# A change to a kernel

A Trainium2 kernel in raw Bass. Each change is traced through the code before it is run; then its result is given, and at the end why.

## The inputs

From the reference program:

~~~python
kernel_name = 'mk_gnn_resnorm_d4_gnn_r64_a3d272'
~~~

The reference program's inputs, by name, type and shape:

~~~text
x: float32 [50000, 256]
src: int32 [25000]
dst: int32 [25000]
L0_gnn_W0_n2e: float32 [256, 256]
L0_gnn_W0_e2n: float32 [256, 256]
L0_gnn_W1_n2e: float32 [256, 256]
L0_gnn_W1_e2n: float32 [256, 256]
L1_gnn_W1: float32 [256, 256]
L1_gnn_att_src1: float32 [4, 64]
L1_gnn_att_dst1: float32 [4, 64]
L1_gnn_b1: float32 [256]
L1_gnn_W2: float32 [256, 256]
L1_gnn_att_src2: float32 [4, 64]
L1_gnn_att_dst2: float32 [4, 64]
L1_gnn_b2: float32 [256]
L2_gnn_W: float32 [256, 256]
L2_gnn_b: float32 [256]
L2_gnn_gamma: float32 [256]
L2_gnn_beta: float32 [256]
L3_gnn_W1: float32 [256, 256]
L3_gnn_a1_src: float32 [4, 64]
L3_gnn_a1_dst: float32 [4, 64]
L3_gnn_b1: float32 [256]
L3_gnn_ln_g: float32 [256]
L3_gnn_ln_b: float32 [256]
L3_gnn_W2: float32 [256, 256]
L3_gnn_a2_src: float32 [1, 256]
L3_gnn_a2_dst: float32 [1, 256]
L3_gnn_b2: float32 [256]
~~~

## The kernel

This version passes the check below. Parts that the changes do not touch are left out, as marked.

~~~python
from contextlib import ExitStack
import concourse.bass as bass
from concourse import mybir
F32 = mybir.dt.float32
B16 = mybir.dt.bfloat16
I32 = mybir.dt.int32
ALU = mybir.AluOpType
ACT = mybir.ActivationFunctionType
AX_X = mybir.AxisListType.X
P = 128
N = 50000
E = 25000
D = 256
KC = D // P
J = 4
# ... lines 16 to 25 left out
C = -(-E // P)
# ... lines 27 to 36 left out
PC = P * C
NR = 2 * PC
TR = C // J
XW = 2 * RW
HEADS = 4
GATHERS = 2
PW = NPAD // P
# ... lines 44 to 49 stand in the diff
assert CLEARS * P * CLEAR == NPAD
assert NPAD - N >= 2 * P and PC == LROWS * LW and TAILP * J + TAIL0 == N
assert N == 2 * E and C == TR * J
LATE = 8
ORDER = [(1, 0)]
for _t in range(TR - 1):
    ORDER.append((0, _t))
    if _t % 6 != 5:
        ORDER.append((1, sum(r for r, _ in ORDER)))
ORDER += [(1, t) for t in range(TR - LATE, TR)] + [(0, TR - 1)]
assert sorted(ORDER) == [(r, t) for r in range(2) for t in range(TR)] and len(ORDER) % 2 == 0
def tiles_in_front(front, late, gaps=0):
    order, mid = [(1, t) for t in range(front)], TR - front - late
    for t in range(TR - 1):
        order.append((0, t))
        if -(-(t + 1) * mid // (TR - 1)) > -(-t * mid // (TR - 1)):
            order.append((1, sum(r for r, _ in order)))
    return order + [(1, t) for t in range(TR - late, TR)] + [None] * gaps + [(0, TR - 1)]
# ... lines 68 to 70 left out
for _t in range(0, TR - 1, 2):
    LAST += [(0, _t), (0, _t + 1), None]
LAST += [(1, t) for t in range(MOVED + 2, TR)] + [(0, TR - 1)]
assert MOVED % 2 == 0 and (TR - MOVED + TR) % 2 == 0
# ... lines 75 to 99 left out
class Links:
    def __init__(self, sem):
        self.sem, self.k = sem, 0
    def link(self, ins):
        ins.then_inc(self.sem, 1)
# ... lines 105 to 120 left out
class Scope:
# ... lines 122 to 132 left out
    def sb(self, name, shape, dt=F32):
        return self.ctx.enter_context(self.nc.sbuf_tensor(f"{self.tag}_{name}", shape, dt))
    def ps(self, name, shape, dt=F32):
        return self.ctx.enter_context(self.nc.psum_tensor(f"{self.tag}_{name}", shape, dt))
    def sem(self, name):
        self.used.append(self.ctx.enter_context(self.nc.semaphore(f"{self.tag}_{name}")))
        return self.used[-1]
    def pool_sem(self, S, name):
        return S["scope"].ctx.enter_context(self.nc.semaphore(f"{self.tag}_{name}"))
# ... lines 142 to 145 left out
def clear_rows(eng, table, zero, n, sem):
    eng.dma_start(table.rearrange("(p r) c -> p r c", p=P)[:, n * CLEAR:(n + 1) * CLEAR, :], zero[:]).then_inc(sem, 16)
def copy_rows(eng, table, x, n, sem):
    if n == TAILN:
        eng.dma_start(table[TAIL0:N, :].rearrange("(p j) w -> p (j w)", j=J), x[TAIL0:N, :].rearrange("(p j) w -> p (j w)", j=J)).then_inc(sem, 16)
    else:
        eng.dma_start(table[n * BLK:(n + 1) * BLK, :].rearrange("(p j) w -> p (j w)", j=J),
                      x[n * BLK:(n + 1) * BLK, :].rearrange("(p j) w -> p (j w)", j=J)).then_inc(sem, 16)
def clear_spare_rows(eng, table, zero, sem):
    spare = NPAD - 2 * P
    eng.dma_start(table[spare:NPAD, :].rearrange("(p j) w -> p j w", j=2), zero[:, 0:2, 0:D]).then_inc(sem, 16)
    eng.dma_start(table[N:N + P, :], zero[:, 0, 0:D]).then_inc(sem, 16)
def tile_rows(table, region, t):
    return table[region * PC:(region + 1) * PC, :].rearrange("(p l) w -> p l w", l=C)[:, J * t:J * (t + 1), :]
def halves(table, which):
    return table.rearrange("(r k) w -> r k w", k=2)[:, which, :]
# ... lines 162 to 165 left out
def setup_phase(nc, S, V, A, T, early):
    with Scope(nc, "su") as s:
# ... lines 168 to 233 left out
        with s.block() as block:
# ... lines 235 to 268 left out
            def _(pool):
                pool.iota(pos[:], [[1, C]], base=0, channel_multiplier=C).then_inc(s_iota, 1)
                pool.iota(iota32[:], [[1, LW]], base=0, channel_multiplier=0).then_inc(s_iota, 1)
# ... lines 272 to 285 left out
                g, s_g = early
                limit = pool.to_reg(N - 1)
                pool.wait_ge(s_src, 32)
                for b in range(len(s_g)):
                    for j in range(J):
                        col = J * b + j
                        pool.indirect_dma_start(out=g[:, col, :], out_offset=None, in_=A["x"],
                                                in_offset=bass.IndirectOffsetOnAxis(ap=S["src32"][:, col:col + 1], axis=0),
                                                bounds_check=limit, oob_is_err=False).then_inc(s_g[b], 16)
# ... lines 295 to 320 left out
            def _(dve):
# ... lines 322 to 361 left out
                dve.tensor_scalar(diag[:, 0, :], S["ident"][:], df[:, 0:1], None, ALU.mult)
                dve.tensor_scalar(diag[:, 1, :], S["ident"][:], df[:, C - 1:C], None, ALU.mult)
# ... lines 364 to 488 left out
                for n in range(3):
# ... lines 490 to 494 left out
                    if n == 0:
                        dve.tensor_scalar(digits[:], digit[:], S["ident"][:, 0:1], None, ALU.mult)
                    else:
                        dve.scalar_tensor_tensor(digits[:], digit[:], S["ident"][:, n:n + 1], digits[:], ALU.mult, ALU.add)
# ... lines 499 to 505 left out
class Homes:
    BITS = (PW - 1).bit_length()
    ROWS = -(-(PW + LW - 1) // LW)
    def __init__(self, S, V, T, s, sums):
        self.S, self.V, self.T, self.sums = S, V, T, sums
        self.lk = Links(s.sem("home_steps"))
        self.raw = s.sb("raw", [P, PW], I32)
        self.row, self.has, self.bare, self.rank, self.over, self.gap, self.home = (
# ... lines 514 to 516 left out
        self.list = s.sb("hlist", [P, self.ROWS, LW])
        self.before = s.sb("before", [P, 1])
        self.first = s.sb("first", [P, 2], I32)
        self.index = s.sb("hindex", [P, self.ROWS], I32)
        self.off = s.sb("hoff", [P, LW.bit_length() - 1], I32)
# ... lines 522 to 526 left out
        self.s_ls = s.pool_sem(S, "list_rows_gathered")
# ... lines 528 to 535 left out
    def gpsimd(self, pool):
        pool.wait_ge(self.s_ix, 1)
        for k in range(self.ROWS):
            pool.indirect_dma_start(out=self.list[:, k, :], out_offset=None, in_=self.T["LIST"],
                                    in_offset=bass.IndirectOffsetOnAxis(ap=self.index[:, k:k + 1], axis=0),
                                    bounds_check=LROWS - 1, oob_is_err=False).then_inc(self.s_ls, 16)
    def vector(self, dve):
# ... lines 543 to 565 left out
        lk.link(dve.tensor_scalar(self.first[:, 1:2], self.first[:, 0:1], LW.bit_length() - 1, None, ALU.arith_shift_right))
        for k in range(LW.bit_length() - 1):
# ... lines 568 to 579 left out
        for b in range(self.BITS):
# ... lines 581 to 585 left out
            lk.link(dve.scalar_tensor_tensor(new[:], self.bit[:, b, :], 0, now[:], ALU.is_equal, ALU.mult))
# ... lines 587 to 590 left out
        dve.wait_ge(self.s_ls, 16 * self.ROWS)
        flat = self.list[:].rearrange("p r w -> p (r w)")
        w = self.ROWS * LW
        for b in range(LW.bit_length() - 1):
# ... lines 595 to 607 left out
        lk.link(dve.scalar_tensor_tensor(self.home[:], self.over[:], float(PC), flat[:, 0:PW], ALU.add, ALU.subtract))
        yield
        lk.settle(dve)
        lk.link(dve.scalar_tensor_tensor(self.home[:], self.over[:], 0.0, self.home[:], ALU.is_ge, ALU.mult))
# ... lines 612 to 614 left out
        lk.link(dve.tensor_tensor(self.home[:], self.home[:], flat[:, 0:PW], ALU.add))
        yield
        lk.settle(dve)
        lk.link(dve.scalar_tensor_tensor(self.home[:], self.home[:], float(-NONE), self.bare[:], ALU.add, ALU.mult))
        yield
        lk.settle(dve)
        lk.link(dve.tensor_tensor(self.home[:], self.home[:], self.row[:], ALU.add))
        yield
        lk.settle(dve)
        dve.tensor_scalar(self.home32[:], self.home[:], float(NONE), None, ALU.add).then_inc(self.s_nu, 1)
    def store(self, sp):
        sp.wait_ge(self.s_nu, 1)
        sp.dma_start(self.T["HOME"].rearrange("(p m) o -> p (m o)", p=P), self.home32[:]).then_inc(self.s_st, 16)
        sp.wait_ge(self.s_st, 16)
        sp.dma_start(self.S["home32"][:].rearrange("p (n j) -> p n j", j=J),
                     self.T["HOME"].rearrange("(n p j) o -> p n (j o)", p=P, j=J)).then_inc(self.s_ho, 16)
# ... lines 631 to 643 stand in the diff
        scales = s.sb("scales", [P, 2])
        head = s.sb("head", [P, 2, D])
        fill0 = s.sb("fill0", [P, D])
        z = [s.sb(f"z{b}", [P, J, D]) for b in range(RR)]
# ... lines 648 to 651 left out
        eq = [s.sb(f"eq{b}", [P, 3, P]) for b in range(DEEP)]
        junk = s.sb("junk", [P, 3, P])
        cnt = [s.sb(f"cnt{b}", [P, 3]) for b in range(2)]
        dist = [s.sb(f"dist{b}", [P, 2]) for b in range(2)]
        idx = [s.sb(f"idx{b}", [P, 2], I32) for b in range(DEEP)]
        tot = [s.sb(f"tot{b}", [P, 2, ow]) for b in range(2)]
# ... lines 658 to 666 stand in the diff
        s_r0 = s.sem("rows_zeroed")
        s_car = s.sem("tail_carried")
        s_row = s.pool_sem(S, "first_rows_gathered")
        s_rep = s.sem("first_rows_repaired")
        s_fix = s.pool_sem(S, "first_rows_scattered")
        s_zr = s.pool_sem(S, "last_hyperedge_gathered")
        s_z = s.sems("runs_loaded", RR)
# ... lines 674 to 682 left out
        s_eq = s.sem("equal_ready")
# ... lines 684 to 686 left out
        s_add = s.pool_sem(S, "rows_added")
# ... lines 688 to 691 left out
        key_lk = Links(s.sem("key_steps"))
        home = Homes(*homes, s, pa[:, 0, 0:1]) if homes else None
        if listing:
            V, holes_list = listing
# ... lines 696 to 701 stand in the diff
            s_ls = s.sem("list_stored")
        sumv = sums[0:PC, :].rearrange("(p c) w -> p c w", c=C)
        up_ticks = TR + 5
        down_ticks = Q + ADD + 1
        def tile(tick, lag):
            t = tick - lag
            return t if 0 <= t < TR else None
# ... lines 709 to 713 left out
        def loaded(q):
            n = (q - 1) // 2
            return n % RR, n // RR, column(q) % J
        with s.block() as block:
            @block.gpsimd
            def _(pool):
# ... lines 720 to 735 stand in the diff
                    pool.wait_ge(s_sv[b], 16 * len(range(b, TR, RR)))
                pool.indirect_dma_start(out=rows[:, 0, :], out_offset=None, in_=sums,
                                        in_offset=bass.IndirectOffsetOnAxis(ap=S["repair32"][:], axis=0),
                                        bounds_check=PC - 1, oob_is_err=False).then_inc(s_row, 16)
                pool.wait_ge(s_rep, 1)
                pool.indirect_dma_start(out=sums, out_offset=bass.IndirectOffsetOnAxis(ap=S["repair32"][:], axis=0),
                                        in_=rows[:, 0, :], in_offset=None,
                                        bounds_check=PC - 1, oob_is_err=False).then_inc(s_fix, 16)
                pool.wait_ge(s_fix, 16)
                pool.indirect_dma_start(out=rows[:, 1, :], out_offset=None, in_=sums,
                                        in_offset=bass.IndirectOffsetOnAxis(ap=S["zpos32"][:], axis=0),
                                        bounds_check=PC, oob_is_err=False).then_inc(s_zr, 16)
                if home:
                    pool.wait_ge(home.s_st, 16)
                for tick in range(down_ticks):
                    q = pair(tick, ADD)
                    if q:
# ... lines 753 to 757 left out
                        for k in range(2):
                            pool.indirect_dma_start(out=nodes, out_offset=bass.IndirectOffsetOnAxis(ap=idx[q % DEEP][:, k:k + 1], axis=0),
                                                    in_=tot[q % 2][:, k, :], in_offset=None, bounds_check=nodes_end,
                                                    compute_op=ALU.add).then_inc(s_add, 16)
                    for col in range(2 * tick, min(2 * tick + 2, C)):
                        if scatter:
                            out, index, data = scatter
                            pool.indirect_dma_start(out=out, out_offset=bass.IndirectOffsetOnAxis(ap=index[:, col:col + 1], axis=0),
                                                    in_=data[:, col:col + 1], in_offset=None, bounds_check=ids_end,
                                                    oob_is_err=False).then_inc(s_side, 16)
                        else:
                            pool.indirect_dma_start(out=S["nsrc32"][:, col:col + 1], out_offset=None, in_=gather,
                                                    in_offset=bass.IndirectOffsetOnAxis(ap=S["src32"][:, col:col + 1], axis=0),
                                                    bounds_check=ids_end, oob_is_err=False).then_inc(s_side, 16)
# ... lines 772 to 774 left out
            def _(dve):
                dve.memset(run[RR - 1][:], 0.0)
                dve.memset(rows[:], 0.0)
                for b in range(DEEP):
                    dve.memset(m[b][:], 1.0)
                dve.tensor_copy(scales[:, 0:1], S["einv_first"][:])
# ... lines 781 to 798 stand in the diff
                    scale_lk.settle(dve)
                    scale_lk.link(dve.reciprocal(iv, iv))
                    yield
                    scale_lk.settle(dve)
                    for j in range(J):
# ... lines 804 to 814 stand in the diff
                        lk.settle(dve)
                        before = rt[:, j - 1, :] if j else run[(t - 1) % RR][:, J - 1, :]
                        col = J * t + j
                        lk.link(dve.scalar_tensor_tensor(rt[:, j, :], before, S["same"][:, col:col + 1], gt[:, j, 0:D], ALU.mult, ALU.add))
                        yield
                    lk.settle(dve)
                    dve.sem_inc(s_run, 1)
                for tick in range(up_ticks):
                    parts = []
                    t = tile(tick, 4)
                    if t is not None:
                        parts.append(accumulate(t))
                    t = tile(tick, 3)
# ... lines 828 to 834 stand in the diff
                            next(steps, None)
                if home:
                    for _ in steps:
                        pass
# ... lines 839 to 864 left out
                def targets(q):
                    b, d, klk = q % 2, q % DEEP, key_lk
                    mine = S["skey"][:, column(q):column(q) + 2]
                    dve.wait_ge(s_pk, q)
                    if q > DEEP:
                        dve.wait_ge(s_tot, q - DEEP)
                        dve.wait_ge(s_add, 32 * (q - DEEP))
                    if q > 2:
# ... lines 873 to 879 stand in the diff
                    klk.link(dve.tensor_tensor(dist[b][:], S["dummy"][:], mine, ALU.subtract))
                    dve.wait_ge(s_eq, q)
                    for k, mask in enumerate(("lower", "lower", "ones")):
                        klk.link(dve.tensor_tensor_reduce(junk[:, k, :], eq[d][:, k, :], S[mask][:], 1.0, 0.0, ALU.mult, ALU.add,
# ... lines 884 to 892 left out
                    klk.link(dve.tensor_tensor(dist[b][:], dist[b][:], mine, ALU.add))
# ... lines 894 to 896 left out
                for tick in range(down_ticks):
                    parts = []
                    q = pair(tick, FILL)
                    if q is not None:
                        parts.append(fill(q) if q else first_fill())
# ... lines 902 to 907 stand in the diff
                    dve.tensor_scalar(S["psrc32"][:], S["nsrc32"][:], 2.0, 1.0, ALU.mult, ALU.add)
            @block.tensor
# ... lines 910 to 921 stand in the diff
                    q = pair(tick, SUM)
                    if q:
                        pe.wait_ge(s_eq, q)
# ... lines 925 to 927 left out
                        e, mt = eq[q % DEEP], m[q % DEEP]
                        pe.matmul(pa[:, 0, 0:ow], e[:, 0, :], mt[:, 0, 0:ow], start=True, stop=False)
                        pe.matmul(pa[:, 0, 0:ow], e[:, 2, :], mt[:, 1, 0:ow], start=False, stop=True)
                        pe.matmul(pa[:, 1, 0:ow], e[:, 1, :], mt[:, 1, 0:ow], start=True, stop=True).then_inc(s_tot, 1)
# ... lines 932 to 935 left out
                    if q is not None:
# ... lines 937 to 943 left out
                        for k in range(2):
                            for i in range(KC):
                                mm = pe.matmul(po[:, k, :], hid[q % 2][:, i, k * P:(k + 1) * P], w2[:, i, 0:D], start=i == 0, stop=i == KC - 1)
                        mm.then_inc(s_m, 1)
                    q = pair(tick, HID)
                    if q is not None:
# ... lines 950 to 952 left out
                        for n in range(KC):
                            for i in range(KC):
                                mm = pe.matmul(pr[:, n, :], w1[:, i, n * P:(n + 1) * P], zt[q % 2][:, i].rearrange("p j n -> p (j n)"),
                                               start=i == 0, stop=i == KC - 1)
                        mm.then_inc(s_h, 1)
                    q = pair(tick, TURN)
                    if q is not None:
# ... lines 960 to 969 left out
                        for i in range(KC):
                            for k in range(2):
                                mm = pe.transpose(pt[q % 2][:, i, k, :], x[:, j0 + k, i * P:(i + 1) * P], S["ident"][:])
# ... lines 973 to 989 stand in the diff
                        act.wait_ge(s_tot, q)
                        act.wait_ge(s_key, q)
                        if q > 2:
                            act.wait_ge(s_add, 32 * (q - 2))
                        if scaled:
                            for k in range(2):
                                c = column(q) + k
                                last = act.activation(tot[q % 2][:, k, :], pa[:, k, 0:ow], ACT.Copy, scale=inv[:, c // J, c % J:c % J + 1])
                        else:
                            last = act.activation(tot[q % 2][:], pa[:, :, 0:ow], ACT.Copy)
                        last.then_inc(s_cp, 1)
                    q = pair(tick, EVICT)
                    if q is not None:
# ... lines 1003 to 1005 left out
                        for k in range(2):
                            if q:
                                c = column(q) + k
                                mm = act.activation(o[q % 2][:, k, :], po[:, k, :], ACT.Copy, scale=S["einv_end"][:, c:c + 1])
                            else:
                                act.wait_ge(s_r0, 1)
                                mm = act.activation(head[:, k, :], po[:, k, :], ACT.Copy, scale=scales[:, k:k + 1])
                        mm.then_inc(s_o, 1)
# ... lines 1014 to 1019 left out
                    q = pair(tick, ZT)
                    if q is not None:
                        act.wait_ge(s_t, q + 1)
# ... lines 1023 to 1028 stand in the diff
                    home.load(sp)
                for tick in range(up_ticks):
                    if tick < TR:
                        nodes_of, sem, n0, n1, x = up
                        if x is not None and tick == 0:
                            clear_spare_rows(sp, nodes_of, S["zero"], sem)
                        for n in range(n0 + (n1 - n0) * tick // TR, n0 + (n1 - n0) * (tick + 1) // TR):
# ... lines 1036 to 1038 left out
                                copy_rows(sp, nodes_of, x, n, sem)
                    t = tile(tick, 4)
                    if t is not None:
                        sp.wait_ge(s_run, t + 1)
# ... lines 1043 to 1051 stand in the diff
                for n in range(TR):
                    if n >= RR:
                        sp.wait_ge(s_t, 2 * (n - RR + 1) + 1)
                    t = TR - 1 - n
                    sp.dma_start(z[n % RR][:], sumv[:, J * t:J * (t + 1), :]).then_inc(s_z[n % RR], 16)
# ... lines 1057 to 1062 stand in the diff
    TN = NREAL
    LD, STAT, VAR, ROOT, SHIFT, NORM, TURN, ZT, PROD, EVICT, STORE = 0, 2, 3, 4, 5, 6, 7, 8, 9, 10, 11
    RA, RO = 9, 8
    with Scope(nc, tag) as s:
# ... lines 1067 to 1075 left out
        pt = [s.ps(f"pt{b}", [P, KC, J, P]) for b in range(2)]
        pm = [s.ps(f"pm{b}", [P, J // 2, 512]) for b in range(2)]
# ... lines 1078 to 1087 left out
        s_os = [s.pool_sem(S, f"out_scattered{b}") for b in range(RO)]
# ... lines 1089 to 1100 left out
        with s.block() as block:
# ... lines 1102 to 1116 left out
            def _(pool):
                rows_end = pool.to_reg(NR - 1)
                for tick in range(ticks):
                    t = tile(tick, STORE)
                    if t is not None:
                        pool.wait_ge(s_o, 2 * t + 2)
                        for j in range(J):
                            col = J * t + j
                            pool.indirect_dma_start(out=T["XH"], out_offset=bass.IndirectOffsetOnAxis(ap=S["home32"][:, col:col + 1], axis=0),
                                                    in_=o[t % RO][:, j, :], in_offset=None, bounds_check=rows_end,
                                                    oob_is_err=False).then_inc(s_os[t % RO], 16)
            @block.tensor
            def _(pe):
                for tick in range(ticks):
                    t = tile(tick, TURN)
                    if t is not None:
# ... lines 1133 to 1135 left out
                        for k in range(KC):
                            for j in range(J):
                                last = pe.transpose(pt[t % 2][:, k, j, :], o[t % RO][:, j, k * P:(k + 1) * P], S["ident"][:])
# ... lines 1139 to 1151 left out
            def _(act):
                for tick in range(ticks):
                    t = tile(tick, ZT)
                    if t is not None:
# ... lines 1156 to 1158 left out
                        act.activation(zt[t % 2][:], pt[t % 2][:], ACT.Copy).then_inc(s_zt, 1)
                    t = tile(tick, NORM)
                    if t is not None:
# ... lines 1162 to 1165 left out
                        act.activation(o[t % RO][:, :, D], S["nodeid"][:, J * t:J * (t + 1)], ACT.Copy)
# ... lines 1167 to 1172 left out
            def _(dve):
# ... lines 1174 to 1191 left out
                def root(q):
# ... lines 1193 to 1201 left out
                    for n in range(4):
# ... lines 1203 to 1209 left out
                        ins = dve.scalar_tensor_tensor(y[:], w[:], 1.5, y[:], ALU.add, ALU.mult)
                        if n == 3:
                            ins.then_inc(s_rs, 1)
# ... lines 1213 to 1248 left out
def batch_norm_phase(nc, S, T):
# ... lines 1250 to 1252 left out
    RA, RY, RZ, RO = 9, 4, 4, 3
    with Scope(nc, tag) as s:
# ... lines 1255 to 1266 left out
        py = s.ps("py", [P, J, KC, P])
# ... lines 1268 to 1318 left out
        with s.block() as block:
# ... lines 1320 to 1401 left out
            def _(act):
                act.wait_ge(s_bn, 1)
                for tick in range(ticks):
                    t = tile(tick, ZT)
                    if t is not None:
# ... lines 1407 to 1409 left out
                        act.activation(zt[t % 2][:], pt[:], ACT.Copy).then_inc(s_zt, 1)
# ... lines 1411 to 1472 left out
                        dve.tensor_scalar(digits[:], digit[:], S["ident"][:, 0:1], None, ALU.mult)
                    else:
                        dve.scalar_tensor_tensor(digits[:], digit[:], S["ident"][:, n:n + 1], digits[:], ALU.mult, ALU.add)
# ... lines 1476 to 1541 left out
class Edges:
    def __init__(self, nc, S, s, table, tw, index, acc, heads, first, slots, load=None, bias=None):
        self.bias, self.s_ad = bias, s.sem("target_logits_biased")
        self.S, self.table, self.tw, self.index, self.heads, self.load, self.acc = S, table, tw, index, heads, load, acc
# ... lines 1546 to 1552 left out
        self.run = [s.sb(f"erun{b}", [P, BC, self.aw]) for b in range(self.nrun)]
        self.s_g = [s.pool_sem(S, f"edge_rows_gathered{b}") for b in range(self.ng)]
        self.s_run = s.sem("runs_ready")
# ... lines 1556 to 1562 left out
        self.s_hp = s.pool_sem(S, "first_runs_gathered")
# ... lines 1564 to 1622 left out
    def gpsimd(self, pool, tick, table_end):
        for b in range(NBAT):
            start = 0 if b < self.ng else self.at(b - self.ng) + 2
            for k in range(WIDTH[b]):
                if start + ((k + b * BC) // BC if b < self.ng else k // GATHERS) != tick:
                    continue
                if b >= self.ng and k == 0:
                    pool.wait_ge(self.s_run, b - self.ng + 1)
                col = b * BC + k
                pool.indirect_dma_start(out=self.g[b % self.ng][:, k, :], out_offset=None, in_=self.table,
                                        in_offset=bass.IndirectOffsetOnAxis(ap=self.index[:, col:col + 1], axis=0),
                                        bounds_check=table_end,
                                        oob_is_err=False).then_inc(self.s_g[b % self.ng], 16)
        if tick == self.join_at() - 1:
# ... lines 1637 to 1639 left out
            pool.indirect_dma_start(out=self.hp[:, :], out_offset=None, in_=self.acc,
                                    in_offset=bass.IndirectOffsetOnAxis(ap=self.S["repair32"][:], axis=0),
                                    bounds_check=PC - 1, oob_is_err=False).then_inc(self.s_hp, 16)
    def landed(self, b):
        return 16 * sum(WIDTH[i] for i in range(b % self.ng, b + 1, self.ng))
    def sync(self, sp, tick):
        if tick == self.begin - 3 and self.load is not None:
            sp.dma_start(self.S["asd"][:], self.load).then_inc(self.s_ld, 16)
        for b in range(NBAT):
            if tick == (self.copy_at(b) + 1 if self.heads else self.at(b) + 2):
                if self.heads:
                    sp.wait_ge(self.s_mc, b + 1)
                else:
                    sp.wait_ge(self.s_run, b + 1)
                sp.dma_start(self.accv[:, b * BC:b * BC + WIDTH[b], :], self.run[b % self.nrun][:, 0:WIDTH[b], :]).then_inc(self.s_sv[b % self.nrun], 16)
    def tensor(self, pe, tick):
        S, H, hw = self.S, self.heads, D // self.heads if self.heads else D
# ... lines 1657 to 1684 left out
    def scalar(self, act, tick):
# ... lines 1686 to 1688 left out
        for b in range(NBAT):
# ... lines 1690 to 1697 left out
            if tick == self.copy_at(b):
                act.wait_ge(self.s_run, b + 1)
                act.activation(self.run[b % self.nrun][:, 0:w, D + H:D + 2 * H],
                               self.view(self.m[b % 2], w)[:, :, 1:w + 1].rearrange("p h c -> p c h"), ACT.Copy).then_inc(self.s_mc, 1)
# ... lines 1702 to 1712 left out
        parts = []
# ... lines 1714 to 1737 left out
    def target_logits(self, dve):
        S, H, lk, ad = self.S, self.heads, self.start_lk, self.ad
# ... lines 1740 to 1744 left out
        own, cap = self.own, self.cap
# ... lines 1746 to 1774 left out
    def logits(self, dve, b):
        S, H, lk, w = self.S, self.heads, self.logit, WIDTH[b]
# ... lines 1777 to 1781 left out
        dve.wait_ge(self.s_g[b % self.ng], self.landed(b))
# ... lines 1783 to 1807 left out
    def weigh(self, dve, b, half):
        H = self.heads
        g = self.g[b % self.ng][:, J * half:J * (half + 1), :]
        if not H:
            if half == 0:
                dve.wait_ge(self.s_g[b % self.ng], self.landed(b))
# ... lines 1814 to 1828 left out
    def accumulate(self, dve, b, half):
        S, lk, n = self.S, self.sums, self.sumw
        g, rt = self.g[b % self.ng], self.run[b % self.nrun]
# ... lines 1832 to 1844 left out
        if J * (half + 1) == WIDTH[b]:
            lk.settle(dve)
            dve.sem_inc(self.s_run, 1)
    def own_exponents(self, dve, b):
        S, H, lk, w, c0 = self.S, self.heads, self.share_lk, WIDTH[b], b * BC
# ... lines 1850 to 1859 left out
        dve.tensor_tensor(ex, self.own[:, c0:c0 + w, :], ex, ALU.subtract).then_inc(self.s_ex, 1)
        yield
    def shares(self, dve, b):
        S, H, lk, w, c0 = self.S, self.heads, self.share_lk, WIDTH[b], b * BC
# ... lines 1864 to 1883 left out
        S, H, lk = self.S, self.heads, self.join_lk
# ... lines 1885 to 1896 left out
                last = dve.tensor_scalar(self.jx[:, h, :], S["ident"][:], self.hp[:, D + H + h:D + H + h + 1], None, ALU.mult)
# ... lines 1898 to 1946 left out
class Nodes:
    def __init__(self, nc, S, s, kind, edges, rows, rw, resid=None, weight=None, out=None, heads=4, self_act=0, flags=None, slots=ORDER, second=None):
        self.S, self.kind, self.rows, self.rw, self.edges = S, kind, rows, rw, edges
# ... lines 1950 to 2002 left out
        if self.second:
# ... lines 2004 to 2021 left out
            self.s_vs = [s.pool_sem(S, f"moved_scattered{b}") for b in range(self.rv)]
        if self.norm:
# ... lines 2024 to 2041 left out
            if not self.mat:
                self.s_zs = s.sems("z_stored", self.rz) if kind == "l1b" else [s.pool_sem(S, f"z_scattered{b}") for b in range(self.rz)]
# ... lines 2044 to 2067 left out
    def pair(self, tick, stage, after=0):
# ... lines 2069 to 2124 left out
    def gpsimd(self, pool, tick, out_end):
        S = self.S
# ... lines 2127 to 2143 left out
        for stage, back in (("vnorm1", 1), ("vout1", 0)):
            now = self.moved(tick, stage)
            if now and now[2] % 2:
                v = now[2] - back
                pool.wait_ge(self.s_vz, v + 1)
                for j in range(J):
                    col = C + J * v + j
                    pool.indirect_dma_start(out=self.second[1], out_offset=bass.IndirectOffsetOnAxis(ap=S["ids32"][:, col:col + 1], axis=0),
                                            in_=self.v[v % self.rv][:, j, :], in_offset=None, bounds_check=out_end,
                                            oob_is_err=False).then_inc(self.s_vs[v % self.rv], 16)
        now = self.tile(tick, "store")
        if now and self.kind == "l3b":
            u, region, t = now
            pool.wait_ge(self.s_z, u + 1)
            for j in range(J):
                col = region * C + J * t + j
                pool.indirect_dma_start(out=self.out, out_offset=bass.IndirectOffsetOnAxis(ap=S["ids32"][:, col:col + 1], axis=0),
                                        in_=self.z[u % self.rz][:, j, :], in_offset=None, bounds_check=out_end,
                                        oob_is_err=False).then_inc(self.s_zs[u % self.rz], 16)
    def tensor(self, pe, tick):
        S = self.S
        now = self.tile(tick, "sum") if self.summed else None
        if now:
            u, region, t = now
            ps, a = self.ps[u % 2], self.a[u % self.ra]
# ... lines 2169 to 2234 left out
    def scalar(self, act, tick):
        S, kind = self.S, self.kind
        now = self.tile(tick, "evict") if self.mat else None
        if now:
# ... lines 2239 to 2248 left out
            else:
# ... lines 2250 to 2253 left out
                for h in range(2):
# ... lines 2255 to 2259 left out
                    act.activation(o[:, js, 0:self.wc], self.pm[h][:, :, 0:self.wc], ACT.Copy).then_inc(self.s_o, 1)
# ... lines 2261 to 2338 left out
        parts = []
# ... lines 2340 to 2379 left out
        S = self.S
# ... lines 2381 to 2389 left out
    def weigh(self, dve, u, region, t):
# ... lines 2391 to 2393 left out
        run = e.run[b % e.nrun][:, k0:k0 + J, 0:D]
# ... lines 2395 to 2401 left out
        if sa < J:
            dve.wait_ge(self.s_in[u % self.ra], self.loaded(u))
            own = by_head(a[:, sa:J, 0:D])
            lk.link(dve.tensor_tensor(own, own, spread(sh[:, 0, k0 + sa:k0 + J, :], hw), ALU.mult))
            yield
        ins = dve.tensor_tensor(by_head(part[:]), by_head(run), spread(sh[:, 1, k0:k0 + J, :], hw), ALU.mult)
        if self.summed:
            ins.then_inc(self.s_sum, 1)
# ... lines 2410 to 2412 left out
    def sum_up(self, dve, u, region, t):
# ... lines 2414 to 2417 left out
        if self.heads == 1:
            run, sh = e.run[b % e.nrun][:, k0:k0 + J, 0:D], e.share[b % 2]
# ... lines 2420 to 2438 left out
        S, a, lk, col = self.S, self.a[u % self.ra], self.body_lk, region * C + J * t
# ... lines 2440 to 2539 left out
    def root(self, dve, q):
# ... lines 2541 to 2548 left out
        for n in range(4):
# ... lines 2550 to 2556 left out
            ins = dve.scalar_tensor_tensor(y[:], w[:], 1.5, y[:], ALU.add, ALU.mult)
            if n == 3:
                ins.then_inc(self.s_rs, 1)
# ... lines 2560 to 2577 left out
    def add_neighbours(self, dve, u, region, t):
        S, a, e = self.S, self.a[u % self.ra], self.edges
        b, k0 = t // 2, t % 2 * J
        run = e.run[b % e.nrun]
        dve.wait_ge(e.s_run, b + 1)
# ... lines 2583 to 2585 left out
        for j in range(J):
            last = dve.scalar_tensor_tensor(a[:, j, 0:D], run[:, k0 + j, 0:D], S["dinvs"][:, J * t + j:J * t + j + 1], a[:, j, 0:D], ALU.mult, ALU.add)
# ... lines 2588 to 2590 left out
    def batch_stats(self, dve, u, region, t):
        S, o = self.S, self.o[u % self.ro]
        dve.wait_ge(self.s_o, u + 1)
        n = region * TR + t
# ... lines 2595 to 2602 left out
def layer_phase(nc, S, tag, node, edge, first=5):
    with Scope(nc, tag) as s:
# ... lines 2605 to 2608 left out
        assert edges.share_at(NBAT - 1) + 1 < edges.spot[TR - 1] + nodes.L["pre"]
        with s.block() as block:
# ... lines 2611 to 2617 left out
            def _(pool):
                table_end, out_end = pool.to_reg(edges.table.shape[0] - 1), pool.to_reg(N - 1)
# ... lines 2620 to 2637 left out
def gnn_kernel(nc, A, out):
    T = {
# ... lines 2640 to 2644 left out
        "LIST": nc.dram_tensor("LIST", (LROWS, LW), F32).ap(),
# ... lines 2646 to 2657 left out
    with Scope(nc, "k") as s:
        S = {"scope": s, "cleared0": s.sem("cleared0"), "cleared1": s.sem("cleared1")}
        for name, shape, dt in (
# ... lines 2661 to 2665 left out
            ("ident", [P, P], F32), ("ones", [P, P], F32), ("spread_in", [P, P], F32),
# ... lines 2667 to 2681 left out
        with Scope(nc, "z") as z:
# ... lines 2683 to 2693 left out
                S["r_" + name] = z.sb("r_" + name, [P, D])
            with Scope(nc, "v") as v:
                V = {name: v.sb(name, [P, w], dt) for name, w, dt in (
                    ("midx", C, I32), ("meta", C, I32), ("posf", C, F32), ("iota", LW, F32), ("holes1", 1, F32),
# ... lines 2698 to 2704 stand in the diff
                                      scatter=(T["META"], V["midx"], V["meta"]), listing=(V, T["LIST"]))
                hyper_layer_phase(nc, S, "e1", T["NS0"], SW, T["SUMS"], S["w_n2e1"], S["w_e2n1"], T["NS1"], S["cleared1"],
                                  up=(T["NS1"], S["cleared1"], 0, NREAL, A["x"]), homes=(S, V, T), gather=T["HOME"])
            first_nodes_phase(nc, S, A, T)
        asd = h1[0:PC, D:RW].rearrange("(p l) w -> p l w", l=C)
        layer_phase(nc, S, "l1", dict(kind="l1a", rows=h1, rw=RW, weight=S["w_L1b"], out=T["HBT"], self_act=2, slots=FIRST),
                    dict(table=pairs, tw=RW, index=S["psrc32"], acc=T["GSUMS"], load=asd), first=12)
        layer_phase(nc, S, "l2", dict(kind="l1b", rows=T["HBT"], rw=RW, resid=x1, out=T["X2"], self_act=2, slots=FIRST),
                    dict(table=T["HBT"], tw=RW, index=S["nsrc32"], acc=T["GSUMS"], bias=S["logit_b"]), first=12)
        with Scope(nc, "y") as y:
            S["stats"] = y.sb("stats", [P, KC, 2 * TR, 6])
            layer_phase(nc, S, "l3", dict(kind="gcn", rows=T["X2"], rw=SW, weight=S["w_L2"], out=T["AGG"], slots=FIRST),
                        dict(table=T["X2"], tw=SW, index=S["nsrc32"], acc=T["SUMS"][0:PC, :]), first=12)
            batch_norm_phase(nc, S, T)
        layer_phase(nc, S, "l5", dict(kind="l3a", rows=T["HA"], rw=RW, weight=S["w_L3b"], out=T["HBT"], flags=T["BARE"], second=(T["X3"], out)),
                    dict(table=T["HA"], tw=RW, index=S["nsrc32"], acc=T["GSUMS"]))
        layer_phase(nc, S, "l6", dict(kind="l3b", rows=T["HBT"], rw=RW, resid=T["X3"], out=out, heads=1, self_act=4, slots=LAST),
                    dict(table=T["HBT"], tw=RW, index=S["nsrc32"], acc=T["GSUMS1"]))
# ... lines 2723 to 2742 left out
~~~

## The check

Each version is built for the chip and then run in the instruction-level simulator with its race detector on. The run must end, and the outputs must be finite and agree with the reference within bounds. A version can fail by a data race, a semaphore race, a deadlock, NaN or inf, wrong values, a read of memory that it has not written, or a refusal by the build. The simulator fills memory that was never written with NaN and refuses most reads of bytes that still belong to an earlier tile.

## Change 1, to the kernel above

~~~diff
--- before.py
+++ after.py
@@ -44,6 +44,7 @@
 LW = 256
 LROWS = PC // LW
 RG = 8
+RG0 = 15
 CLEAR = 4
 CLEARS = NPAD // (P * CLEAR)
 EARLY = 40
@@ -631,13 +632,14 @@
 def hyper_layer_phase(nc, S, tag, table, tw, sums, w1, w2, nodes, clear, up, scatter=None, listing=None, homes=None, gather=None, early=None):
     RR = 3
     Q = C // 2 + 1
+    ring = len(early[1]) if early else RG
     TURN, ZT, HID, RELU, OUT, EVICT, FILL, KEYS, SUM, COPY, ADD = 1, 2, 3, 4, 5, 6, 7, 7, 9, 10, 11
     DEEP = 4
     scaled = tw > D
     ow = nodes.shape[1]
     filled = CLEARS if up[4] is None else NREAL + 2
     with Scope(nc, tag) as s:
-        g = early[0] if early else s.sb("g", [P, RG * J, tw])
+        g = early[0] if early else s.sb("g", [P, ring * J, tw])
         run = [s.sb(f"run{b}", [P, J, D]) for b in range(RR)]
         inv = s.sb("inv", [P, TR, J]) if scaled else None
         rows = s.sb("rows", [P, 2, D])
@@ -658,9 +660,9 @@
         pt = [s.ps(f"pt{b}", [P, KC, 2, P]) for b in range(2)]
         pr = s.ps("pr", [P, KC, 2 * P])
         po = s.ps("po", [P, 2, D])
-        pk = [s.ps(f"pk{b}", [P, 2, P * 2]) for b in range(2)]
+        pk = s.ps("pk", [P, 2, P * 2])
         pa = s.ps("pa", [P, 2, 512])
-        s_g = early[1] if early else [s.pool_sem(S, f"rows_gathered{b}") for b in range(RG)]
+        s_g = early[1] if early else [s.pool_sem(S, f"rows_gathered{b}") for b in range(ring)]
         s_side = s.pool_sem(S, "side_rows_moved")
         s_run = s.sem("runs_ready")
         s_sv = s.sems("runs_stored", RR)
@@ -696,6 +698,11 @@
             RL = 8
             mark = [s.sb(f"mark{b}", [P, LROWS + LW]) for b in range(RL)]
             listed = s.sb("listed", [P, LW])
+            pl = s.ps("pl", [P, 512])
+            UPMARKS = J // 2
+            marked = [J * t + k for t in range(TR) for k in range(UPMARKS)]
+            marked += [J * t + k for t in range(TR) for k in range(UPMARKS, J)]
+            upward = TR * UPMARKS
             s_mk = s.sem("places_marked")
             s_lm = s.sem("holes_placed")
             s_lc = s.sem("list_copied")
@@ -720,16 +727,16 @@
                 rows_end, nodes_end, ids_end = pool.to_reg(table.shape[0] - 1), pool.to_reg(nodes.shape[0] - 1), pool.to_reg(N - 1)
                 for tick in range(up_ticks):
                     t = tile(tick, 0)
-                    if t is None or early and t < RG:
+                    if t is None or early and t < ring:
                         continue
-                    if t >= RG:
-                        pool.wait_ge(s_run, t - RG + 1)
+                    if t >= ring:
+                        pool.wait_ge(s_run, t - ring + 1)
                     for j in range(J):
                         col = J * t + j
-                        pool.indirect_dma_start(out=g[:, t % RG * J + j, :], out_offset=None, in_=table,
+                        pool.indirect_dma_start(out=g[:, t % ring * J + j, :], out_offset=None, in_=table,
                                                 in_offset=bass.IndirectOffsetOnAxis(ap=S["src32"][:, col:col + 1], axis=0),
-                                                bounds_check=rows_end, oob_is_err=False).then_inc(s_g[t % RG], 16)
-                    if home and t == RG + 2:
+                                                bounds_check=rows_end, oob_is_err=False).then_inc(s_g[t % ring], 16)
+                    if home and t == ring + 2:
                         home.gpsimd(pool)
                 pool.wait_ge(s_r0, 1)
                 for b in range(RR):
@@ -781,18 +788,18 @@
                 dve.tensor_copy(scales[:, 1:2], S["zeinv"][:])
                 dve.drain().then_inc(s_r0, 1)
                 steps = home.vector(dve) if home else None
-                def mark_places(t):
-                    for c in range(J * t, J * (t + 1)):
-                        mk = mark[c % RL]
-                        if c >= RL:
-                            dve.wait_ge(s_lm, c - RL + 1)
+                def mark_places(n0, n1):
+                    for n in range(n0, n1):
+                        c, mk = marked[n], mark[n % RL]
+                        if n >= RL:
+                            dve.wait_ge(s_lm, n - RL + 1)
                         dve.tensor_scalar(mk[:, 0:LROWS], V["iota"][:, 0:LROWS], V["place"][:, 0, c:c + 1], None, ALU.is_equal)
                         dve.tensor_scalar(mk[:, LROWS:LROWS + LW], V["iota"][:], V["place"][:, 1, c:c + 1], V["posf"][:, c:c + 1],
                                           ALU.is_equal, ALU.mult).then_inc(s_mk, 1)
                         yield
                 def scale(t):
-                    gt, iv = g[:, t % RG * J:(t % RG + 1) * J, :], inv[:, t, :]
-                    dve.wait_ge(s_g[t % RG], 16 * J * (t // RG + 1))
+                    gt, iv = g[:, t % ring * J:(t % ring + 1) * J, :], inv[:, t, :]
+                    dve.wait_ge(s_g[t % ring], 16 * J * (t // ring + 1))
                     scale_lk.settle(dve)
                     scale_lk.link(dve.tensor_scalar(iv, gt[:, :, D], 1.0, None, ALU.max))
                     yield
@@ -804,11 +811,11 @@
                         scale_lk.link(dve.tensor_scalar(gt[:, j, 0:D], gt[:, j, 0:D], iv[:, j:j + 1], 0.0, ALU.mult, ALU.max))
                         yield
                 def accumulate(t):
-                    gt, rt = g[:, t % RG * J:(t % RG + 1) * J, :], run[t % RR]
+                    gt, rt = g[:, t % ring * J:(t % ring + 1) * J, :], run[t % RR]
                     if scaled:
                         scale_lk.settle(dve)
                     else:
-                        dve.wait_ge(s_g[t % RG], 16 * J * (t // RG + 1))
+                        dve.wait_ge(s_g[t % ring], 16 * J * (t // ring + 1))
                     if t >= RR:
                         dve.wait_ge(s_sv[t % RR], 16 * (t // RR))
                     for j in range(J):
@@ -828,7 +835,7 @@
                     if t is not None and scaled:
                         parts.append(scale(t))
                     if listing and tick < TR:
-                        parts.append(mark_places(tick))
+                        parts.append(mark_places(UPMARKS * tick, UPMARKS * (tick + 1)))
                     take_turns(parts)
                     if home:
                         for _ in range(2):
@@ -873,7 +880,7 @@
                         dve.wait_ge(s_key, q - 2)
                     klk.settle(dve)
                     for k, (spread_tile, own) in enumerate(((0, 0), (1, 1), (0, 1))):
-                        ins = dve.tensor_scalar(eq[d][:, k, :], pk[b][:, spread_tile, 0:P], mine[:, own:own + 1], None, ALU.is_equal)
+                        ins = dve.tensor_scalar(eq[d][:, k, :], pk[:, spread_tile, 0:P], mine[:, own:own + 1], None, ALU.is_equal)
                         if k == 2:
                             ins.then_inc(s_eq, 1)
                         yield
@@ -902,6 +909,8 @@
                     q = pair(tick, KEYS)
                     if q:
                         parts.append(targets(q))
+                    if listing and upward + tick < C:
+                        parts.append(mark_places(upward + tick, upward + tick + 1))
                     take_turns(parts)
                 if gather is not None:
                     dve.wait_ge(s_side, 16 * C)
@@ -910,12 +919,13 @@
             def _(pe):
                 if home:
                     home.tensor(pe)
+                def list_holes(n):
+                    pe.wait_ge(s_mk, n + 1)
+                    pe.matmul(pl[0:LROWS, 0:LW], mark[n % RL][:, 0:LROWS], mark[n % RL][:, LROWS:LROWS + LW],
+                              start=n == 0, stop=n == C - 1).then_inc(s_lm, 1)
                 if listing:
-                    for c in range(C):
-                        pe.wait_ge(s_mk, c + 1)
-                        pe.matmul(pa[0:LROWS, 0, 0:LW], mark[c % RL][:, 0:LROWS], mark[c % RL][:, LROWS:LROWS + LW],
-                                  start=c == 0, stop=c == C - 1).then_inc(s_lm, 1)
-                    pe.wait_ge(s_lc, 1)
+                    for n in range(upward):
+                        list_holes(n)
                 pe.wait_ge(s_run, TR)
                 pe.matmul(po[:, 0, :], S["join"][:], run[(TR - 1) % RR][:, J - 1, :], start=True, stop=True).then_inc(s_car, 1)
                 for tick in range(down_ticks):
@@ -973,17 +983,16 @@
                         mm.then_inc(s_t, 1)
                     q = pair(tick, KEYS - 1)
                     if q:
-                        if q > 2:
-                            pe.wait_ge(s_eq, q - 2)
+                        if q > 1:
+                            pe.wait_ge(s_eq, q - 1)
                         for k in range(2):
                             key = S["skey"][:, column(q) + k:column(q) + k + 1].to_broadcast([P, P])
-                            mm = pe.transpose(pk[q % 2][:, k, 0:P], key, S["ident"][:])
+                            mm = pe.transpose(pk[:, k, 0:P], key, S["ident"][:])
                         mm.then_inc(s_pk, 1)
+                    if listing and upward + tick < C:
+                        list_holes(upward + tick)
             @block.scalar
             def _(act):
-                if listing:
-                    act.wait_ge(s_lm, C)
-                    act.activation(listed[0:LROWS, :], pa[0:LROWS, 0, 0:LW], ACT.Copy).then_inc(s_lc, 1)
                 for tick in range(down_ticks):
                     q = pair(tick, COPY)
                     if q:
@@ -1023,6 +1032,9 @@
                         if q >= 2:
                             act.wait_ge(s_h, q - 1)
                         act.activation(zt[q % 2][:], pt[q % 2][:], ACT.Copy).then_inc(s_zt, 1)
+                if listing:
+                    act.wait_ge(s_lm, C)
+                    act.activation(listed[0:LROWS, :], pl[0:LROWS, 0:LW], ACT.Copy).then_inc(s_lc, 1)
             @block.sync
             def _(sp):
                 if home:
@@ -1043,9 +1055,6 @@
                         sp.dma_start(sumv[:, J * t:J * (t + 1), :], run[t % RR][:]).then_inc(s_sv[t % RR], 16)
                 if home:
                     home.store(sp)
-                if listing:
-                    sp.wait_ge(s_lc, 1)
-                    sp.dma_start(holes_list, listed[0:LROWS, :]).then_inc(s_ls, 16)
                 for b in range(RR):
                     sp.wait_ge(s_sv[b], 16 * len(range(b, TR, RR)))
                 sp.wait_ge(s_fix, 16)
@@ -1057,6 +1066,8 @@
                 if home:
                     sp.wait_ge(home.s_ho, 16)
                 if listing:
+                    sp.wait_ge(s_lc, 1)
+                    sp.dma_start(holes_list, listed[0:LROWS, :]).then_inc(s_ls, 16)
                     sp.wait_ge(s_ls, 16)
 def first_nodes_phase(nc, S, A, T):
     tag = "n0"
@@ -2698,7 +2709,7 @@
                     ("nodef", PW, F32), ("mcol", PW, F32))}
                 V["place"] = v.sb("place", [P, 2, C])
                 with Scope(nc, "w") as w:
-                    early = (w.sb("g", [P, RG * J, D]), [w.pool_sem(S, f"first_rows_gathered{b}") for b in range(RG)])
+                    early = (w.sb("g", [P, RG0 * J, D]), [w.pool_sem(S, f"first_rows_gathered{b}") for b in range(RG0)])
                     setup_phase(nc, S, V, A, T, early)
                     hyper_layer_phase(nc, S, "e0", A["x"], D, T["SUMS"], S["w_n2e0"], S["w_e2n0"], T["NS0"], S["cleared0"],
                                       up=(T["NS0"], S["cleared0"], EARLY, CLEARS, None), early=early,
~~~

### Trace

1. The diff, hunk by hunk.
- `RG0 = 15` is new.
- `ring` replaces `RG` in the hyper layer phase. It is 15 in e0 through `early` and 8 in e1.
- `pk` goes from two PSUM tiles to one.
- For `listing`: new PSUM tile `pl`, the column order `marked`, `UPMARKS = 2`, `upward`.
- Pool gathers use `% ring`; `home.gpsimd` runs at `ring + 2`.
- `mark_places` takes a range; `scale` and `accumulate` use `ring`.
- Half of the marks move to the down loop.
- The `eq` reads use the single `pk`.
- `list_holes` replaces the PE loop; the PE wait on `s_lc` goes.
- The key transposes wait for `s_eq >= q - 1`.
- The ACT copy and the SP store of the list move to their queues' ends.
- The outer `g` and its semaphores grow to 15 slots.

2. PSUM banks. `pt` is 2 x 2*2*128 fp32, two banks. `pr` is 2*256 fp32, one. `po` is one. The old `pk` was two and `pa` (2*512) is two: 8 before. Now `pk` is 2*256*4 = 2048 bytes, one bank, and `pl` is 512*4, one bank: 2+1+1+1+2+1 = 8. In e1 there is no `pl`, so 7. Every size is a whole bank, so nothing straddles or shares one.

3. Can the long accumulation in `pl` lose its sum? It starts at n = 0 and stays open over `po`, `pr`, `pt`, `pk` and `pa` groups with their own `start=True`. The Trainium skill's PSUM page says that a first-matmul flag clears bits only in its own 2 KiB bank and written quadrants. Nobody else writes `pl`. The n = 0 matmul overwrites, 1 to 195 add on columns 0 to 255, partitions 0 to 97. The sum is intact.

4. Column coverage. C = 196, TR = 49, J = 4. `marked` first gives 4t, 4t+1 (98 entries), then 4t+2, 4t+3 (98 entries), each column once. `upward` = 98. Up tick 0 marks n = 0, 1; tick 24 marks 48, 49; tick 48 marks 96, 97. Down tick 0 marks n = 98; tick 97 marks 195; tick 98 fails `upward + tick < C`. `down_ticks` = 99 + 11 + 1 = 111, so all fit. PE runs 0..97 before `pe.wait_ge(s_run, TR)` and then one per tick with the same index.

5. Mark slots. DVE n = 8 waits `s_lm >= 1`, n = 98 waits `s_lm >= 91`, n = 195 waits 188. PE n waits `s_mk >= n + 1`, DVE increments on the second write of each mark. Slot n % 8 is reused only after matmul n - 8. `V["iota"]`, `V["place"]` and `V["posf"]` must now live through the down loop; V's scope encloses e0, and the printed lines of e0 only read them.

6. Could the split marking deadlock at the turn? PE's 98 upward matmuls need only marks of ticks 0..48. Then PE takes `s_run >= 49`, which DVE signals by the end of its up loop, and gives `s_car`. The DVE repair code between the loops is left out, but no mark from the down loop is needed for `s_car`. At down tick 0 PE waits for mark 98, issued after that repair; the repair needs `s_row` and `s_car`, both available already.

7. `pk` with one buffer. PE at tick T writes keys for q = T - 6 after `s_eq >= T - 7`. That comes from `targets(T - 7)`, which DVE runs in its own tick T. The increment sits on the third read, k == 2; DVE is FIFO, so the two earlier reads precede it. q = 1 has no wait and no earlier reader; q = 2 waits 1; q = 98 waits 97. DVE in turn waits `s_pk >= q`, incremented on the second transpose. PE write and DVE read of this bank strictly alternate, so no collision. Lines 884 to 892 are left out; a read of `pk` there after `s_eq` would have been just as uncovered by the old wait.

8. Does the tighter wait close a cycle? Previously PE tick T needed DVE tick T - 1, now DVE tick T. What DVE tick T needs: `s_pk >= T - 7` from PE tick T - 1; `s_tot >= T - 11` from PE tick T - 2; `s_add >= 32(T - 11)` from Pool tick T, which follows ACT's COPY of tick T - 1, which needs PE's SUM of tick T - 2. `fill(T - 7)` uses the EVICT of ACT tick T - 1, fed by PE's OUT of tick T - 2. The mark in tick T needs `s_lm` from PE tick T - 8. All are PE ticks below T. Tick 8 (q = 2): PE waits for `targets(1)` in DVE tick 8's predecessor or equal; with KEYS = 7 and lag 7, `targets(1)` is in DVE tick 8, whose `s_pk >= 1` came in PE tick 7. No cycle.

9. PE `list_holes(98 + T)` at the end of tick T needs the mark of DVE tick T, which by step 8 needs only earlier PE ticks. SUM of tick T waits `s_eq >= T - 9`, older still. No cycle here either.

10. The removed `pe.wait_ge(s_lc, 1)` guarded `pa` against ACT's read. That read now takes `pl`, written by no later matmul; `pa` is left to the sums. ACT waits `s_lm >= 196` at its end and PE reaches 196 without ACT's final part. `pl[0:98, 0:256]` is fully written. SP waits `s_lc`, stores, waits `s_ls >= 16`. `LIST` is read by `Homes.gpsimd`, created only in e1, after e0's end.

11. Ring of 15. Setup's loop `for b in range(len(s_g))` issues 60 gathers, columns 0..59, slot b holding tile b. Pool skips t < 15. t = 15: waits `s_run >= 1`, slot 0, `s_g[0]` reaches 128 = 16*4*(15//15+1). t = 30: `s_run >= 16`, slot 0, 192. t = 48: `s_run >= 34`, slot 3, threshold 16*4*4 = 256; tiles 3, 18, 33, 48 give 4*64. `accumulate` waits the same counts. Each slot's next gathers come after the wait on the previous ones, so no mixed fill of a semaphore.

12. In e1 `ring` is 8, so `home.gpsimd` stays at t = 10 and `g` keeps its shape.

13. Space. `g` grows from 32*1024 = 32768 to 60*1024 = 61440 bytes per partition, +28672, live in setup and e0. e0's tiles with it (runs 12288, z 12288, marks 11328, eq 6144 and the rest) come to roughly 136 KB. The persistent tiles are partly left out; an estimate of 45 to 55 KB for them and V gives about 190 KB, below 208 KiB. Setup's tiles are not printed, so the total cannot be formed. Semaphores grow by 7 held for the kernel.

14. Weighing. No race, cycle, count error or illegal operand was found. The riskiest new access is the transpose into the single `pk`, closed by `pe.wait_ge(s_eq, q - 1)` with the increment on the third read. What remains open is SBUF space for the 28 KiB growth, in setup or e0; that would be a build refusal. The forecast is a pass.

Verdict before the run: it passes the check (chance of passing: 83 in 100).

### Result

The version passed the check. It also gave the right result on a Trainium2 chip.

## Why change 1 passed

A near version failed with a data race:

~~~text
PsumBankConflict: PSUM bank conflict (core 0): PE WRITE(e0_pk) and the earlier DVE READ(e0_pk) both use PSUM bank 4, partitions 0-31, and nothing orders them: the earlier instruction is DVE instruction #633 and engine PE is only synchronized with DVE instructions through #627.
Prior Instruction I-2308 : DVE TensorScalarPtr out=[dt.float32@e0_eq1_set+128:[[384, 128], [1, 128]]] in=[dt.float32@e0_pk_set+384:[[512, 128], [1, 128]], dt.float32@z_skey_set+195:[[196, 128], [1, 1]]] op0=AluOpType.is_equal reverse0=False op1=AluOpType.bypass reverse1=False apply_transpose=False is_tensor_scalar_addr=False is_scalar_tensor_tensor=False is_tensor_tensor_scan=False negate_second_output=False 
[cut]
~~~

From that version to this one (the hunks that bear on the fault; 3 others are left out):

~~~diff
--- before.py
+++ after.py
@@ -661,5 +661,5 @@
         pr = s.ps("pr", [P, KC, 2 * P])
         po = s.ps("po", [P, 2, D])
-        pk = s.ps("pk", [P, 2, 2, P])
+        pk = s.ps("pk", [P, 2, P * 2])
         pa = s.ps("pa", [P, 2, 512])
         s_g = early[1] if early else [s.pool_sem(S, f"rows_gathered{b}") for b in range(ring)]
@@ -881,5 +881,5 @@
                     klk.settle(dve)
                     for k, (spread_tile, own) in enumerate(((0, 0), (1, 1), (0, 1))):
-                        ins = dve.tensor_scalar(eq[d][:, k, :], pk[:, b, spread_tile, :], mine[:, own:own + 1], None, ALU.is_equal)
+                        ins = dve.tensor_scalar(eq[d][:, k, :], pk[:, spread_tile, 0:P], mine[:, own:own + 1], None, ALU.is_equal)
                         if k == 2:
                             ins.then_inc(s_eq, 1)
@@ -984,9 +984,9 @@
                     q = pair(tick, KEYS - 1)
                     if q:
-                        if q > 2:
-                            pe.wait_ge(s_eq, q - 2)
+                        if q > 1:
+                            pe.wait_ge(s_eq, q - 1)
                         for k in range(2):
                             key = S["skey"][:, column(q) + k:column(q) + k + 1].to_broadcast([P, P])
-                            mm = pe.transpose(pk[:, q % 2, k, :], key, S["ident"][:])
+                            mm = pe.transpose(pk[:, k, 0:P], key, S["ident"][:])
                         mm.then_inc(s_pk, 1)
                     if listing and upward + tick < C:
~~~

The easiest place to break was the key buffer, cut from two PSUM tiles to one. `pk` is now `[P, 2, P * 2]`, 2 × 256 × 4 = 2048 bytes, exactly one bank. PE's transposes for q and DVE's three `is_equal` reads for q - 1 therefore meet in the same bank.

The line that keeps it right is `if q > 1: pe.wait_ge(s_eq, q - 1)`. `s_eq` is incremented on the read with k == 2, the last of the three, and DVE's queue is FIFO. In the other direction, DVE waits with `dve.wait_ge(s_pk, q)`.

The near version kept two halves in one bank (`[P, 2, 2, P]`, indexed by `q % 2`) with the old `if q > 2: pe.wait_ge(s_eq, q - 2)`. The bytes were disjoint, but the bank was shared. The message shows DVE #633 reading `e0_pk_set+384` with `z_skey_set+195` into `e0_eq1`. That is the k = 1 read of the b = 1 half, likely q = 1. The unordered PE write is likely the q = 2 transpose, which had no `s_eq` wait at all.

The deciding rule comes from the PSUM page and the message: guard PSUM by bank and quadrant, not by address. In the kernel before the change, separate one-bank tiles `pk0` and `pk1` made the q - 2 wait enough.

The trace in hindsight. The forecast was right. Step 7 decided it: one bank, the wait at `q - 1`, the increment on the third read. Step 8 rightly showed that the tighter wait closes no cycle.

Step 7 left open any `pk` read in the left-out lines, and step 6 rested on left-out repair code; the pass shows no fault from either in these runs. Step 13 guessed the persistent tiles ("an estimate of 45 to 55 KB"). The result settles that the 28672 extra bytes fit, but not the guessed total. It also settles that the seven added semaphores fit.

To carry over. When double-buffered PSUM tiles are folded into one bank, check that the writer waits for the last read of the immediately preceding use, even if the two halves occupy different bytes, and recheck that the tighter wait closes no cycle.
